# A change to a kernel

A Trainium2 kernel in raw Bass. Each change is traced through the code before it is run; then its result is given, and at the end why.

## The inputs

From the reference program:

~~~python
kernel_name = 'mk_prb_d2_jaxref_r8_a8e5d1'
~~~

The reference program's inputs, by name, type and shape:

~~~text
L0_attn_x: float32 [4, 256, 256]
L0_attn_w_qkv: float32 [256, 6144]
L0_attn_w_gates: float32 [256, 16]
L0_attn_w_out: float32 [2048, 256]
L0_ffn_router_weight: float32 [16, 256]
L0_ffn_e_bias: float32 [16]
L0_ffn_w_up: float32 [16, 256, 128]
L0_ffn_w_down: float32 [16, 128, 256]
L0_ffn_shared_up: float32 [256, 512]
L0_ffn_shared_down: float32 [512, 256]
L1_attn_Wq: float32 [2048, 256]
L1_attn_Wk: float32 [2048, 256]
L1_attn_Wv: float32 [2048, 256]
L1_attn_Wo: float32 [256, 2048]
L1_ffn_router_w: float32 [8, 256]
L1_ffn_gate_w: float32 [8, 704, 256]
L1_ffn_up_w: float32 [8, 704, 256]
L1_ffn_down_w: float32 [8, 256, 704]
~~~

## The kernel

This version passes the check below. Parts that the changes do not touch are left out, as marked.

~~~python
from contextlib import ExitStack
import concourse.bass as bass
from concourse import mybir
F32 = mybir.dt.float32
F32R = mybir.dt.float32r
U32 = mybir.dt.uint32
ALU = mybir.AluOpType
ACT = mybir.ActivationFunctionType
X_AXIS = mybir.AxisListType.X
P = 128
D = 256
KC = D // P
SEQS = 4
TILES = 8
TOK = TILES * P
HALF = TOK // 2
HEADS = 16
PAIRS = HEADS // 2
E0, SHARED, E1 = 16, 4, 8
UNITS = E0 + SHARED
FULL, TAIL = 5, 64
CH = FULL + 1
ROWS = 2 * P
SLOTS = 2 * TOK // ROWS + E1 - 1
JOBS = CH // 2
JOB_COLS = [2 * KC * 2 * P] * (JOBS - 1) + [KC * 2 * P + KC * P]
JOB_AT = [sum(JOB_COLS[:k]) for k in range(JOBS)]
GU = FULL * KC * 2 * P + KC * P
CAP = 50.0
SCALE = float(P) ** -0.5
CLIP = 1024.0
NEG = -1e30
EPS = 1e-5
def bass_two_layers(nc, x_d, const_d, alibi_d, qk_d, v_d, o_d, router_d, up_d, down_d, gu_d, down1_d,
                    route_d, sorted_d, outputs_d, out_d):
    with ExitStack() as ctx:
        def sb(name, shape, dt=F32):
            return ctx.enter_context(nc.sbuf_tensor(name, shape, dt))
        def sem(name):
            return ctx.enter_context(nc.semaphore(name))
        H1 = 2 * 2 * CH * HALF
        parts = sb("parts", [P, H1 + 2 * GU + 2 * CH * D], F32R)
        def region(at, *dims):
            n = 1
            for d in dims:
                n *= d
            names = " ".join(f"a{i}" for i in range(len(dims)))
            sizes = {f"a{i}": d for i, d in enumerate(dims)}
            return parts[:, at:at + n].rearrange(f"p ({names}) -> p {names}", **sizes)
        qk_w = region(0, 2, 2, KC, 2 * P)
        v_w = region(2048, 2, KC, 2 * P)
        h0_p = region(3072, 2, 2, TOK)
        z_p = region(7168, 2, 2, TOK)
        o_w = region(11264, 2, 2, D)
        h1_p = region(0, 2, 2, CH, ROWS)
        gu_w = region(H1, 2, GU)
        down1_w = region(H1 + 2 * GU, 2, CH, D)
        up_w = region(H1, 2, 2, KC, P)
        down_w = region(H1 + 1024, 2, 2, D)
        xn_t = sb("xn_t", [P, 2, KC, TOK], F32R)
        xs_t = xn_t[:, :, :, :].rearrange("p a b c -> p (a b c)")[:, 0:4 * KC * ROWS].rearrange(
            "p (a b c d) -> p a b c d", a=2, b=2, c=KC)
        router_w = sb("router_w", [P, 2, KC, 32], F32R)
        x_sb = sb("x_sb", [P, TILES, D])
# ... lines 65 to 67 left out
        y_back = qk[:, :, :, :].rearrange("p a b t -> p (a b t)").rearrange(
            "p (t c d) -> p t c d", t=TILES, c=2)
# ... lines 70 to 81 left out
        down1_raw = sb("down1_raw", [P, CH * D])
# ... lines 83 to 100 left out
        zeros = gu_raw[:, GU - D:GU]
# ... lines 102 to 126 left out
        weight = small[:, 2, 0:2 * TILES].rearrange("p (c t) -> p c t", c=2)
        groups = sb("groups", [P, TILES, 4])
        choice = sb("choice", [P, TILES, 16])
# ... lines 130 to 135 left out
        psum = ctx.enter_context(nc.psum_tensor("psum", [P, 8, 512], F32))
# ... lines 137 to 146 left out
        route_loaded, zeros_set, zeros_stored = sem("route_loaded"), sem("zeros_set"), sem("zeros_stored")
        selection_ready, placed, placed_read = sem("selection_ready"), sem("placed"), sem("placed_read")
        rows_ready, sorted_rows = sem("rows_ready"), sem("sorted_rows")
        xs_loaded = [sem(f"xs_loaded{s}") for s in range(2)]
        xs_turned, xs_hi, xs_split = sem("xs_turned"), sem("xs_hi"), sem("xs_split")
        y_copied, y_stored = sem("y_copied"), [sem(f"y_stored{s}") for s in range(2)]
        y_loaded = [sem(f"y_loaded{t}") for t in range(TILES)]
        qk_w_hi, qk_w_split = sem("qk_w_hi"), sem("qk_w_split")
        v_w_hi, v_w_split = sem("v_w_hi"), sem("v_w_split")
        o_w_hi, o_w_split = sem("o_w_hi"), sem("o_w_split")
        up_w_hi, up_w_split = sem("up_w_hi"), sem("up_w_split")
        down_w_hi, down_w_split = sem("down_w_hi"), sem("down_w_split")
        gu_w_hi, gu_w_split = sem("gu_w_hi"), sem("gu_w_split")
        down1_w_hi, down1_w_split = sem("down1_w_hi"), sem("down1_w_split")
# ... lines 161 to 177 left out
        gu_done, silu_done, mul_done, hid1_hi, hid1_split = (sem("gu_done"), sem("silu_done"), sem("mul_done"),
                                                             sem("hid1_hi"), sem("hid1_split"))
        down1_done, final = sem("down1_done"), sem("final")
# ... lines 181 to 185 left out
        def _(sp):
# ... lines 187 to 190 left out
            for L in range(2):
                W = 32 if L == 0 else E1
                def load_qk(h, s):
                    sp.dma_start(qk_raw[:, s, :], qk_d[L][h]).then_inc(qk_loaded[s], 16)
                def load_v(p):
                    sp.dma_start(v_raw[:, :], v_d[L][p]).then_inc(v_loaded, 16)
                def load_o(p):
                    sp.dma_start(o_raw[:, :], o_d[L][p]).then_inc(o_loaded, 16)
                def load_alibi(h, s):
                    sp.dma_start(alibi[:, s, :], alibi_d[h]).then_inc(alibi_loaded[s], 16)
# ... lines 201 to 212 left out
                if L == 0:
                    for u in range(2):
                        sp.dma_start(up_raw[:, u, :], up_d[u]).then_inc(up_loaded[u], 16)
                        sp.dma_start(down_raw[:, u, :], down_d[u]).then_inc(down_loaded[u], 16)
                    sp.dma_start(gu_raw[:, TILES * D:TILES * D + 2 * P + 16], route_d).then_inc(route_loaded, 16)
                    sp.wait_ge(zeros_set, 1)
                    with sp.Fori(0, SLOTS * 2) as i:
                        sp.dma_start(sorted_d[bass.ds(i * P, P), :], zeros).then_inc(zeros_stored, 16)
                def next_pair(p, first=False):
                    sp.wait_ge(qk_w_split, 2 * p + (L * HEADS + 1))
                    load_qk(2 * p + 2, 0)
                    sp.wait_ge(v_w_split, p + (L * PAIRS + 1))
                    load_v(p + 1)
                    sp.wait_ge(qk_w_split, 2 * p + (L * HEADS + 2))
                    load_qk(2 * p + 3, 1)
                    if not first:
                        sp.wait_ge(o_w_split, p + L * PAIRS)
                        load_o(p)
                    if L == 1:
                        sp.wait_ge(max_ready, 16 * p + 8)
                        load_alibi(2 * p + 2, 0)
                        sp.wait_ge(max_ready, 16 * p + 16)
                        load_alibi(2 * p + 3, 1)
# ... lines 236 to 247 left out
                else:
                    def load_rows(s, parity):
                        for i in range(2):
                            sp.dma_start(xs[:, parity, i, :],
                                         sorted_d[bass.ds(s * ROWS + i * P, P), :]).then_inc(xs_loaded[parity], 16)
                    def store_outputs(s, parity):
                        sp.wait_ge(y_copied, s + 1)
                        for i in range(2):
                            sp.dma_start(outputs_d[bass.ds(s * ROWS + i * P, P), :],
                                         y_out[:, parity, i, :]).then_inc(y_stored[parity], 16)
                    sp.wait_ge(sorted_rows, 16 * 2 * TILES)
                    for s in range(2):
# ... lines 260 to 265 left out
                            sp.wait_ge(xs_turned, 2 * i + (r + 2))
                            load_rows(2 * i + (r + 3), 1 - r)
                            store_outputs(2 * i + r, r)
                    for s in range(SLOTS - 3, SLOTS):
                        store_outputs(s, s % 2)
            for j in range(4):
                sp.wait_ge(final, 2 * j + 2)
                sp.dma_start(out_d[:, 2 * j:2 * j + 2, :], x_sb[:, 2 * j:2 * j + 2, :]).then_inc(stored, 16)
            sp.wait_ge(stored, 64)
        @block.tensor
        def _(pe):
            def product(out, w, x, first, last):
                nc.tensor.matmul(out, w[1], x[0], start=first, stop=False)
                nc.tensor.matmul(out, w[0], x[1], start=False, stop=False)
                return nc.tensor.matmul(out, w[0], x[0], start=False, stop=last)
            def xn_half(kc, half):
                return tuple(xn_t[:, i, kc, half * HALF:(half + 1) * HALF] for i in range(2))
            def xn_tile(kc, t):
                return tuple(xn_t[:, i, kc, t * P:(t + 1) * P] for i in range(2))
            def turn_xn(L, half):
                if L == 0 and half == 0:
                    pe.wait_ge(const_loaded, 16)
                pe.wait_ge(xn_ready, TILES * L + 4 * half + 4)
                for kc in range(KC):
                    for t in range(4):
                        last = nc.tensor.transpose(psum[:, 2 + 2 * half + kc, t * P:(t + 1) * P],
                                                   xn[L][:, 4 * half + t, kc * P:(kc + 1) * P], ident)
                    last.then_inc(xn_turned, 1)
            def router(L, half):
                W = 32 if L == 0 else E1
                if half == 0:
                    pe.wait_ge(router_split, L + 1)
                for t in range(4 * half, 4 * half + 4):
                    for kc in range(KC):
                        last = product(psum[:, 6, t * W:(t + 1) * W], xn_tile(kc, t),
                                       (router_w[:, 0, kc, 0:W], router_w[:, 1, kc, 0:W]), kc == 0, kc == KC - 1)
                if half == 1:
                    last.then_inc(logits_done, 1)
# ... lines 304 to 361 left out
            def turn_probs(head, first, b):
                pe.wait_ge(probs_ready, 4 * head + (b + 1))
                if not (first and b < 2):
                    pe.wait_ge(turned_copied, 4 * head + (b - 1))
                for c in range(3):
                    last = nc.tensor.transpose(psum[:, prt_bank[b % 2], c * P:(c + 1) * P],
                                               pr[:, b, c * P:(c + 1) * P], ident)
                last.then_inc(turned, 1)
# ... lines 370 to 434 left out
            def attend_last(L):
                for b in range(SEQS):
                    attend(L * HEADS + HEADS - 1, L * PAIRS + PAIRS - 1, 1, b, False)
            def up(u, s, first):
                pe.wait_ge(up_w_split, u + 1)
                for half in range(2):
                    if not first:
                        pe.wait_ge(relu_done, 2 * u + (half - 3))
                    for kc in range(KC):
                        w = tuple(up_w[:, s, i, kc, :] for i in range(2))
                        last = product(psum[:, up_bank[2 * s + half], :], w, xn_half(kc, half), kc == 0, kc == KC - 1)
                    last.then_inc(up_done, 1)
# ... lines 447 to 456 left out
            def down(u, s, first):
                pe.wait_ge(down_w_split, u + 1)
                for j in range(4):
                    down_two(u, s, j, 4 * u + j, first)
            def turn_rows(s, parity, bank):
                pe.wait_ge(xs_loaded[parity], 16 * s + (32 - 16 * parity))
                if isinstance(s, int) and s == 0:
                    pe.wait_ge(scores_read, 8 * HEADS)
                if not (isinstance(s, int) and s < 3):
                    pe.wait_ge(xs_split, s - 1)
                for kc in range(KC):
                    for i in range(2):
                        last = nc.tensor.transpose(psum[:, bank, kc * ROWS + i * P:kc * ROWS + (i + 1) * P],
                                                   xs[:, parity, i, kc * P:(kc + 1) * P], ident)
                last.then_inc(xs_turned, 1)
            def gate_up(s, parity, k):
                n = JOBS * s + k
                bank = 2 * ((JOBS * parity + k) % 2)
                if k == 0:
                    pe.wait_ge(xs_split, s + 1)
                pe.wait_ge(gu_w_split, n + 1)
                if not (isinstance(s, int) and JOBS * s + k < 2):
                    pe.wait_ge(mul_done, n - 1)
                for c in (2 * k, 2 * k + 1):
                    parts_of = 2 if c < FULL else 1
                    for g in range(parts_of):
                        for kc in range(KC):
                            col = c * KC * 2 * P + kc * parts_of * P + g * P
                            last = product(psum[:, up_bank[bank + c % 2], g * ROWS:(g + 1) * ROWS],
                                           (gu_w[:, 0, col:col + P], gu_w[:, 1, col:col + P]),
                                           (xs_t[:, parity, 0, kc, :], xs_t[:, parity, 1, kc, :]),
                                           kc == 0, kc == KC - 1)
                last.then_inc(gu_done, 1)
            def down1(s, parity):
                pe.wait_ge(down1_w_split, s + 1)
                pe.wait_ge(hid1_split, JOBS * s + JOBS)
                if not (isinstance(s, int) and s < 2):
                    pe.wait_ge(y_copied, s - 1)
                for i in range(2):
                    for c in range(CH):
                        h = tuple(h1_p[:, parity, part, c, i * P:(i + 1) * P] for part in range(2))
                        w = tuple(down1_w[:, part, c, :] for part in range(2))
                        last = product(psum[:, down_bank[parity], i * D:(i + 1) * D], h, w, c == 0, c == CH - 1)
                last.then_inc(down1_done, 1)
            def slot(s, parity, more=True):
                gate_up(s, parity, 0)
                if more:
                    turn_rows(s + 1, 1 - parity, 7 - parity)
                gate_up(s, parity, 1)
                down1(s - 1, 1 - parity)
                gate_up(s, parity, 2)
            for L in range(2):
                before = None if L == 0 else (o_added, 4 * PAIRS - 1)
                for half in range(2):
# ... lines 511 to 540 left out
                else:
# ... lines 542 to 547 left out
                    gate_up(0, 0, 2)
                    pe.wait_ge(pad_zero, 2)
                    slot(1, 1)
                    with pe.Fori(1, (SLOTS - 1) // 2) as i:
                        slot(2 * i, 0)
                        slot(2 * i + 1, 1)
                    slot(SLOTS - 1, 0, more=False)
                    down1(SLOTS - 1, 0)
        @block.scalar
        def _(act):
            def hi_part(dst, src):
                return nc.scalar.activation(dst, src, ACT.Copy)
            def split_router(L):
                W = 32 if L == 0 else E1
                act.wait_ge(router_loaded, 16 * (L + 1))
                if L == 1:
                    act.wait_ge(logits_done, 1)
                hi_part(router_w[:, 0, :, 0:W], router_raw[:, :, 0:W]).then_inc(router_hi, 1)
            def split_qk(L, p, s, old):
                head = 2 * p + (L * HEADS + s)
                act.wait_ge(qk_loaded[s], 16 * p + 16 * (L * PAIRS + 1))
                if old:
                    act.wait_ge(qk_done, 4 * head - 4)
                hi_part(qk_w[:, s, 0, :, :].rearrange("p a b -> p (a b)"), qk_raw[:, s, :]).then_inc(qk_w_hi, 1)
            def split_v(L, p, old):
                pair = p + L * PAIRS
                act.wait_ge(v_loaded, 16 * pair + 16)
                if old:
                    act.wait_ge(v_done, 4 * pair)
                hi_part(v_w[:, 0, :, :].rearrange("p a b -> p (a b)"), v_raw[:, :]).then_inc(v_w_hi, 1)
            def split_o(L, p, old):
                pair = p + L * PAIRS
                act.wait_ge(o_loaded, 16 * pair + 16)
                if old:
                    act.wait_ge(o_done, 4 * pair)
                hi_part(o_w[:, 0, :, :].rearrange("p a b -> p (a b)"), o_raw[:, :]).then_inc(o_w_hi, 1)
            def split_up(u, s, old):
                act.wait_ge(up_loaded[s], 8 * u + (16 - 8 * s))
                if old:
                    act.wait_ge(up_done, 2 * u - 2)
                hi_part(up_w[:, s, 0, :, :].rearrange("p a b -> p (a b)"), up_raw[:, s, :]).then_inc(up_w_hi, 1)
            def split_down(u, s, old):
                act.wait_ge(down_loaded[s], 8 * u + (16 - 8 * s))
                if old:
                    act.wait_ge(down_done, 4 * u - 4)
                hi_part(down_w[:, s, 0, :], down_raw[:, s, :]).then_inc(down_w_hi, 1)
            def split_gu(s, k):
                act.wait_ge(gu_loaded[k], 16 * s + 16)
                if not (isinstance(s, int) and s == 0):
                    act.wait_ge(gu_done, JOBS * s + (k - JOBS + 1))
                cols = slice(JOB_AT[k], JOB_AT[k] + JOB_COLS[k])
                hi_part(gu_w[:, 0, cols], gu_raw[:, cols]).then_inc(gu_w_hi, 1)
            def split_down1(s):
                act.wait_ge(down1_loaded, 16 * s + 16)
                if not (isinstance(s, int) and s == 0):
                    act.wait_ge(down1_done, s)
                hi_part(down1_w[:, 0, :, :].rearrange("p a b -> p (a b)"), down1_raw[:, :]).then_inc(down1_w_hi, 1)
            def take_rows(s, parity, bank):
                act.wait_ge(xs_turned, s + 1)
                hi_part(xs_t[:, parity, 0, :, :].rearrange("p c r -> p (c r)"), psum[:, bank, :]).then_inc(xs_hi, 1)
            def copy_turned(head, b):
                act.wait_ge(turned, 4 * head + (b + 1))
                nc.scalar.activation(pr_t[:, b, :], psum[:, prt_bank[b % 2], 0:3 * P],
                                     ACT.Copy).then_inc(turned_copied, 1)
            def softcap(head):
                for b in range(SEQS):
                    act.wait_ge(scores_done, 4 * head + (b + 1))
                    nc.scalar.activation(sc[:, b, :], psum[:, score_bank[b % 2], 0:3 * P], ACT.Tanh,
                                         scale=SCALE / CAP).then_inc(scores_read, 1)
# ... lines 617 to 629 left out
            def take_z(head, pair, s, old):
                for j in range(2):
                    act.wait_ge(z_done, 2 * head + (j + 1))
                    if old and s == 0 and j == 0:
                        act.wait_ge(o_done, 4 * pair)
                    hi_part(z_p[:, s, 0, j * HALF:(j + 1) * HALF], psum[:, z_bank[j], :]).then_inc(z_hi, 1)
            def copy_v(pair, j):
                act.wait_ge(v_done, 4 * pair + (j + 1))
                nc.scalar.activation(v_sb[:, 2 * j:2 * j + 2, :].rearrange("p a b -> p (a b)"),
                                     psum[:, proj_bank[j % 2], :], ACT.Copy).then_inc(v_copied, 1)
            def copy_qk(head, s, turning=None, jobs=range(4)):
                for j in jobs:
                    if turning is not None:
                        copy_turned(turning, j)
                    act.wait_ge(qk_done, 4 * head + (j + 1))
                    nc.scalar.activation(qk[:, s, j % 2, (j // 2) * HALF:(j // 2 + 1) * HALF],
                                         psum[:, proj_bank[j % 2], :], ACT.Copy).then_inc(qk_copied, 1)
            def pair_steps(L, p, first=False, last=False):
                pair = p + L * PAIRS
                def weights0():
                    if not last:
                        split_qk(L, p + 1, 0, True)
                    if not first:
                        split_o(L, p - 1, not (isinstance(p, int) and p == 1))
                def weights1():
                    if not last:
                        split_qk(L, p + 1, 1, True)
                        split_v(L, p + 1, True)
# ... lines 658 to 711 left out
            def unit(u, s, up_old, down_old, more=True):
                if more:
                    split_up(u + 1, 1 - s, up_old)
                act.wait_ge(hid_split, 2 * u)
                hidden(u, s)
                split_down(u, s, down_old)
            def silu(s, parity, k):
                n, at = JOBS * s + k, (JOBS * parity + k) % 2
                act.wait_ge(gu_done, n + 1)
                if not (isinstance(s, int) and JOBS * s + k < 2):
                    act.wait_ge(mul_done, n - 1)
                nc.scalar.activation(gate1[:, at, :, :], psum[:, 2 * at:2 * at + 2, 0:ROWS],
                                     ACT.Silu).then_inc(silu_done, 1)
            def take_hidden(s, parity, k):
                act.wait_ge(mul_done, JOBS * s + (k + 1))
                at = (JOBS * parity + k) % 2
                if k < JOBS - 1:
                    last = hi_part(h1_p[:, parity, 0, 2 * k:2 * k + 2, :], hid1[:, at, :, :])
                else:
                    hi_part(h1_p[:, parity, 0, 2 * k, :], hid1[:, at, 0, :])
                    last = hi_part(h1_p[0:TAIL, parity, 0, FULL, :], hid1[0:TAIL, at, 1, :])
                last.then_inc(hid1_hi, 1)
            def copy_outputs(s, parity):
                act.wait_ge(down1_done, s + 1)
                if not (isinstance(s, int) and s < 2):
                    act.wait_ge(y_stored[parity], 16 * s - 16 * parity)
                nc.scalar.activation(y_out[:, parity, :, :].rearrange("p i d -> p (i d)"),
                                     psum[:, down_bank[parity], :], ACT.Copy).then_inc(y_copied, 1)
            def slot(s, parity, more=True):
                silu(s, parity, 0)
                take_hidden(s - 1, 1 - parity, 2)
                if more:
                    split_gu(s + 1, 0)
                    take_rows(s + 1, 1 - parity, 7 - parity)
                silu(s, parity, 1)
                take_hidden(s, parity, 0)
                if more:
                    split_gu(s + 1, 1)
                copy_outputs(s - 1, 1 - parity)
                silu(s, parity, 2)
                take_hidden(s, parity, 1)
                split_down1(s)
                if more:
                    split_gu(s + 1, 2)
            for L in range(2):
                end = L * HEADS + HEADS - 1
                for half in range(2):
                    act.wait_ge(var_ready, 2 * L + half + 1)
                    tiles = slice(4 * half, 4 * half + 4)
                    nc.scalar.activation(std[:, tiles], var_eps[:, tiles], ACT.Sqrt).then_inc(std_ready, 1)
# ... lines 762 to 792 left out
                else:
# ... lines 794 to 802 left out
                    split_down1(0)
                    split_gu(1, 2)
                    slot(1, 1)
                    with act.Fori(1, (SLOTS - 1) // 2) as i:
                        slot(2 * i, 0)
                        slot(2 * i + 1, 1)
                    slot(SLOTS - 1, 0, more=False)
                    take_hidden(SLOTS - 1, 0, 2)
                    copy_outputs(SLOTS - 1, 0)
        @block.gpsimd
        def _(pool):
            def mask(head, b):
                pool.wait_ge(scores_read, 4 * head + (b + 1))
                blocks = sc[:, b, :].rearrange("p (c k) -> p c k", c=3)[:, 0:3:2, :]
                nc.gpsimd.tensor_tensor(blocks, blocks, future.unsqueeze(1).to_broadcast([P, 2, P]),
                                        ALU.add).then_inc(masked, 1)
            nc.gpsimd.memset(zeros, 0.0).then_inc(zeros_set, 1)
            pool.wait_ge(const_loaded, 16)
            with pool.Fori(0, HEADS) as head:
                for b in range(SEQS):
                    mask(head, b)
            pool.wait_ge(rows_ready, 1)
            pool.wait_ge(zeros_stored, 16 * 2 * SLOTS)
            pool.wait_ge(xn_ready, 2 * TILES)
            for t in range(TILES):
                for choice_no in range(2):
                    nc.gpsimd.indirect_dma_start(sorted_d, bass.IndirectOffsetOnAxis(token_row[:, choice_no, t:t + 1], 0),
                                                 xn[1][:, t, :], None).then_inc(sorted_rows, 16)
                    pool.wait_ge(sorted_rows, 32 * t + (16 * choice_no + 16))
            def gather_gu(s):
                for k in range(JOBS):
                    if s > 0:
                        pool.wait_ge(gu_w_split, JOBS * (s - 1) + k + 1)
                    nc.gpsimd.indirect_dma_start(gu_raw[:, JOB_AT[k]:JOB_AT[k] + JOB_COLS[k]], None, gu_d[k],
                                                 bass.IndirectOffsetOnAxis(weight_row[:, s:s + 1], 0)
                                                 ).then_inc(gu_loaded[k], 16)
            def gather_down(s):
                if s > 0:
                    pool.wait_ge(down1_w_split, s)
                nc.gpsimd.indirect_dma_start(down1_raw[:, :], None, down1_d,
                                             bass.IndirectOffsetOnAxis(weight_row[:, s:s + 1], 0)
                                             ).then_inc(down1_loaded, 16)
            gather_gu(0)
            gather_down(0)
            pool.wait_ge(qk_done, 8 * HEADS)
            for parity in range(2):
                nc.gpsimd.memset(h1_p[TAIL:P, parity, :, FULL, :].bitcast(F32), 0.0).then_inc(pad_zero, 1)
            gather_gu(1)
            for s in range(2, SLOTS):
                gather_gu(s)
                gather_down(s - 1)
            gather_down(SLOTS - 1)
            for parity in range(2):
                pool.wait_ge(y_stored[parity], 32 * ((SLOTS + 1 - parity) // 2))
            for t in range(TILES):
                for choice_no in range(2):
                    nc.gpsimd.indirect_dma_start(y_back[:, t, choice_no, :], None, outputs_d,
                                                 bass.IndirectOffsetOnAxis(token_row[:, choice_no, t:t + 1], 0)
                                                 ).then_inc(y_loaded[t], 16)
        @block.vector
        def _(dve):
            links = [0]
            def link(ins):
                links[0] += 1
                ins.then_inc(dve_chain, 1)
                dve.wait_ge(dve_chain, links[0])
            def lo_part(dst, src, hi):
                return nc.vector.tensor_tensor(dst, src, hi.bitcast(F32), ALU.subtract)
            def split_router(L):
                W = 32 if L == 0 else E1
                dve.wait_ge(router_hi, L + 1)
                lo_part(router_w[:, 1, :, 0:W], router_raw[:, :, 0:W], router_w[:, 0, :, 0:W]).then_inc(router_split, 1)
            def split_qk(L, p, s):
                head = 2 * p + (L * HEADS + s)
                dve.wait_ge(qk_w_hi, head + 1)
                lo_part(qk_w[:, s, 1, :, :].rearrange("p a b -> p (a b)"), qk_raw[:, s, :],
                        qk_w[:, s, 0, :, :].rearrange("p a b -> p (a b)")).then_inc(qk_w_split, 1)
            def split_v(L, p):
                dve.wait_ge(v_w_hi, p + (L * PAIRS + 1))
                lo_part(v_w[:, 1, :, :].rearrange("p a b -> p (a b)"), v_raw[:, :],
                        v_w[:, 0, :, :].rearrange("p a b -> p (a b)")).then_inc(v_w_split, 1)
            def split_o(L, p):
                dve.wait_ge(o_w_hi, p + (L * PAIRS + 1))
                lo_part(o_w[:, 1, :, :].rearrange("p a b -> p (a b)"), o_raw[:, :],
                        o_w[:, 0, :, :].rearrange("p a b -> p (a b)")).then_inc(o_w_split, 1)
            def split_up(u, s):
                dve.wait_ge(up_w_hi, u + 1)
                lo_part(up_w[:, s, 1, :, :].rearrange("p a b -> p (a b)"), up_raw[:, s, :],
                        up_w[:, s, 0, :, :].rearrange("p a b -> p (a b)")).then_inc(up_w_split, 1)
            def split_down(u, s):
                dve.wait_ge(down_w_hi, u + 1)
                lo_part(down_w[:, s, 1, :], down_raw[:, s, :], down_w[:, s, 0, :]).then_inc(down_w_split, 1)
            def split_gu(s, k):
                dve.wait_ge(gu_w_hi, JOBS * s + (k + 1))
                cols = slice(JOB_AT[k], JOB_AT[k] + JOB_COLS[k])
                lo_part(gu_w[:, 1, cols], gu_raw[:, cols], gu_w[:, 0, cols]).then_inc(gu_w_split, 1)
            def split_down1(s):
                dve.wait_ge(down1_w_hi, s + 1)
                lo_part(down1_w[:, 1, :, :].rearrange("p a b -> p (a b)"), down1_raw[:, :],
                        down1_w[:, 0, :, :].rearrange("p a b -> p (a b)")).then_inc(down1_w_split, 1)
            def take_rows(s, parity, bank):
                dve.wait_ge(xs_hi, s + 1)
                lo_part(xs_t[:, parity, 1, :, :].rearrange("p c r -> p (c r)"), psum[:, bank, :],
                        xs_t[:, parity, 0, :, :].rearrange("p c r -> p (c r)")).then_inc(xs_split, 1)
            def variances(L, half):
                tiles = range(4 * half, 4 * half + 4)
                if L == 0:
                    dve.wait_ge(x_loaded[half], 16)
                for t in tiles:
                    if L == 1 and t % 2 == 0:
                        dve.wait_ge(y_added, 4 * (UNITS - 2) + last_jobs.index((UNITS - 1, t // 2)) + 1)
                    last = nc.vector.bn_stats(stats[:, t, :], x_sb[:, t, :])
                link(last)
                for t in tiles:
                    last = nc.vector.bn_aggr(mean_var[:, t, :], stats[:, t, :])
                link(last)
                four = slice(4 * half, 4 * half + 4)
                nc.vector.tensor_scalar(var_eps[:, four], mean_var[:, four, 1], EPS, None,
                                        ALU.add).then_inc(var_ready, 1)
# ... lines 922 to 933 left out
            def split_xn(L, half):
                for kc in range(KC):
                    dve.wait_ge(xn_hi, 4 * L + 2 * half + kc + 1)
                    cols = slice(half * HALF, (half + 1) * HALF)
                    lo_part(xn_t[:, 1, kc, cols], psum[:, 2 + 2 * half + kc, :],
                            xn_t[:, 0, kc, cols]).then_inc(xn_split, 1)
# ... lines 940 to 950 left out
            def router_scores(L):
                W = 32 if L == 0 else E1
# ... lines 953 to 992 left out
            def choose0_rank(t):
                rank_of(choice[:, t:t + 4, :], E0, 4, beats, ties, tri16, rank[:, t:t + 4, :])
            def choose0_weights():
                prob = sig[:, :, 0:E0]
                link(nc.vector.tensor_scalar(rank[:, :, :], rank[:, :, :], 2.0, None, ALU.is_lt))
                link(nc.vector.tensor_tensor(rank[:, :, :], rank[:, :, :], prob, ALU.mult))
                link(nc.vector.tensor_reduce(per_tile[:, 0, :], rank[:, :, :], X_AXIS, ALU.add))
                link(nc.vector.tensor_scalar(per_tile[:, 0, :], per_tile[:, 0, :], 1e-20, None, ALU.add))
                link(nc.vector.reciprocal(per_tile[:, 1, :], per_tile[:, 0, :]))
                link(nc.vector.tensor_tensor(coef[:, :, 0:E0], rank[:, :, :],
                                             per_tile[:, 1, :].unsqueeze(2).to_broadcast([P, TILES, E0]), ALU.mult))
            def choose1():
                rank_of(sig[:, :, 0:E1], E1, TILES, beats1, ties1, tri8, rank[:, :, 0:E1])
                chosen = selected.rearrange("p (t e) -> p t e", e=E1)
                nc.vector.tensor_scalar(chosen, rank[:, :, 0:E1], 2.0, None, ALU.is_lt).then_inc(selection_ready, 1)
                dve.wait_ge(selection_ready, 1)
                link(nc.vector.tensor_tensor(coef[:, :, 0:E1], chosen, sig[:, :, 0:E1], ALU.mult))
            def read_places():
                dve.wait_ge(placed, 1)
                n = TILES * E1
                dve.wait_ge(zeros_stored, 16 * 2 * SLOTS)
                nc.vector.tensor_copy(position, psum[:, score_bank[1], 0:n])
                nc.vector.tensor_copy(count, psum[:, score_bank[1], n:n + E1]).then_inc(placed_read, 1)
                dve.wait_ge(placed_read, 1)
            def choose_rows():
                link(nc.vector.tensor_scalar(used, count, 0.5, None, ALU.is_gt))
                for k in range(1, TOK // ROWS):
# ... lines 1020 to 1050 left out
            def clip_scores(head):
                for b in range(SEQS):
                    dve.wait_ge(scores_done, 4 * head + (b + 1))
                    nc.vector.tensor_scalar(sc[:, b, :], psum[:, score_bank[b % 2], 0:3 * P], -CLIP / SCALE,
                                            CLIP / SCALE, ALU.max, ALU.min).then_inc(scores_read, 1)
# ... lines 1056 to 1077 left out
                def gate_at(b):
                    return sig[:, 2 * b:2 * b + 2, bass.ds(2 * p + (E0 + s), 1)].rearrange("p a b -> p (a b)")
                def add(j):
                    if adding is not None:
                        add_out(adding, j)
# ... lines 1083 to 1097 left out
            def take_z(head, s):
                for j in range(2):
                    dve.wait_ge(z_hi, 2 * head + (j + 1))
                    cols = slice(j * HALF, (j + 1) * HALF)
                    lo_part(z_p[:, s, 1, cols], psum[:, z_bank[j], :], z_p[:, s, 0, cols]).then_inc(z_split, 1)
            def add_out(pair, j):
                dve.wait_ge(o_done, 4 * pair + (j + 1))
                x2 = x_sb[:, 2 * j:2 * j + 2, :].rearrange("p a b -> p (a b)")
                nc.vector.tensor_tensor(x2, psum[:, proj_bank[j % 2], :], x2, ALU.add).then_inc(o_added, 1)
# ... lines 1107 to 1159 left out
            def hidden_lo(u, s):
                for half in range(2):
                    dve.wait_ge(hid_hi, 2 * u + (half + 1))
                    cols = slice(half * HALF, (half + 1) * HALF)
                    lo_part(h0_p[:, s, 1, cols], hid[:, half, :], h0_p[:, s, 0, cols]).then_inc(hid_split, 1)
# ... lines 1165 to 1178 left out
            def add_unit(u):
                for j in range(4):
                    add_two(u, j, 4 * u + j)
            def unit(u, s, more=True):
                if more:
                    split_up(u + 1, 1 - s)
                hidden_lo(u, s)
                split_down(u, s)
                add_unit(u - 1)
            def multiply(s, parity, k):
                n, at = JOBS * s + k, (JOBS * parity + k) % 2
                dve.wait_ge(silu_done, n + 1)
                if not (isinstance(s, int) and JOBS * s + k < 2):
                    dve.wait_ge(hid1_split, n - 1)
                if k < JOBS - 1:
                    last = nc.vector.tensor_tensor(hid1[:, at, :, :], gate1[:, at, :, :],
                                                   psum[:, 2 * at:2 * at + 2, ROWS:2 * ROWS], ALU.mult)
                else:
                    nc.vector.tensor_tensor(hid1[:, at, 0, :], gate1[:, at, 0, :], psum[:, 2 * at, ROWS:2 * ROWS],
                                            ALU.mult)
                    last = nc.vector.tensor_tensor(hid1[0:TAIL, at, 1, :], gate1[0:TAIL, at, 1, :],
                                                   psum[TAIL:2 * TAIL, 2 * at + 1, 0:ROWS], ALU.mult)
                last.then_inc(mul_done, 1)
            def take_hidden(s, parity, k):
                dve.wait_ge(hid1_hi, JOBS * s + (k + 1))
                at = (JOBS * parity + k) % 2
                if k < JOBS - 1:
                    last = lo_part(h1_p[:, parity, 1, 2 * k:2 * k + 2, :], hid1[:, at, :, :],
                                   h1_p[:, parity, 0, 2 * k:2 * k + 2, :])
                else:
                    lo_part(h1_p[:, parity, 1, 2 * k, :], hid1[:, at, 0, :], h1_p[:, parity, 0, 2 * k, :])
                    last = lo_part(h1_p[0:TAIL, parity, 1, FULL, :], hid1[0:TAIL, at, 1, :],
                                   h1_p[0:TAIL, parity, 0, FULL, :])
                last.then_inc(hid1_split, 1)
            def slot(s, parity, more=True):
                multiply(s, parity, 0)
                take_hidden(s - 1, 1 - parity, 2)
                if more:
                    split_gu(s + 1, 0)
                    take_rows(s + 1, 1 - parity, 7 - parity)
                multiply(s, parity, 1)
                take_hidden(s, parity, 0)
                if more:
                    split_gu(s + 1, 1)
                multiply(s, parity, 2)
                take_hidden(s, parity, 1)
                split_down1(s)
                if more:
                    split_gu(s + 1, 2)
            def add_choices(t):
                dve.wait_ge(y_loaded[t], 32)
                link(nc.vector.scalar_tensor_tensor(out=x_sb[:, t, :], in0=y_back[:, t, 0, :],
                                                    scalar=weight[:, 0, t:t + 1], in1=x_sb[:, t, :],
                                                    op0=ALU.mult, op1=ALU.add))
                nc.vector.scalar_tensor_tensor(out=x_sb[:, t, :], in0=y_back[:, t, 1, :],
                                               scalar=weight[:, 1, t:t + 1], in1=x_sb[:, t, :],
                                               op0=ALU.mult, op1=ALU.add).then_inc(final, 1)
            for L in range(2):
                variances(L, 0)
                normalise_x(L, 0)
                if L == 1:
                    for n in range(4, 8):
# ... lines 1241 to 1257 left out
                def add_last_out():
                    for j in range(4):
                        add_out(L * PAIRS + PAIRS - 1, j)
# ... lines 1261 to 1274 left out
                else:
# ... lines 1276 to 1285 left out
                    split_down1(0)
                    split_gu(1, 2)
                    slot(1, 1)
                    with dve.Fori(1, (SLOTS - 1) // 2) as i:
                        slot(2 * i, 0)
                        slot(2 * i + 1, 1)
                    slot(SLOTS - 1, 0, more=False)
                    take_hidden(SLOTS - 1, 0, 2)
                    dve.wait_ge(o_added, 8 * PAIRS)
                    for t in range(TILES):
                        add_choices(t)
def kernel(L0_attn_x, L0_attn_w_qkv, L0_attn_w_gates, L0_attn_w_out, L0_ffn_router_weight, L0_ffn_e_bias,
           L0_ffn_w_up, L0_ffn_w_down, L0_ffn_shared_up, L0_ffn_shared_down, L1_attn_Wq, L1_attn_Wk, L1_attn_Wv,
           L1_attn_Wo, L1_ffn_router_w, L1_ffn_gate_w, L1_ffn_up_w, L1_ffn_down_w):
    import numpy as np
    import concourse.bacc as bacc
    from concourse.bass_utils import run_bass_kernel_spmd
    def a(v):
        return np.asarray(v)
    def chunks(w):
        return w.reshape(KC, P, -1).transpose(1, 0, 2)
    def attention_weights(wq, wk, wv, wo):
        q, k = (chunks(w).reshape(P, KC, HEADS, P).transpose(2, 0, 1, 3) for w in (wq, wk))
        qk = np.concatenate([q, k], axis=3).reshape(HEADS, P, KC * 2 * P)
        v = chunks(wv).reshape(P, KC, PAIRS, 2 * P).transpose(2, 0, 1, 3).reshape(PAIRS, P, KC * 2 * P)
        o = wo.reshape(PAIRS, 2, P, D).transpose(0, 2, 1, 3).reshape(PAIRS, P, 2 * D)
        return qk, v, o
    HD = HEADS * P
# ... lines 1314 to 1322 left out
    def inner(w):
        w = w.transpose(0, 2, 1).reshape(E1, KC, P, -1).transpose(0, 2, 1, 3)
        return w[..., 0:wide].reshape(E1, P, KC, FULL, P).transpose(0, 1, 3, 2, 4), w[..., wide:]
# ... lines 1326 to 1332 left out
    def before(n):
        return np.broadcast_to(np.tril(np.ones((n, n), np.float32), -1).reshape(1, n * n), (P, n * n))
# ... lines 1335 to 1349 left out
    def give(name, array):
        arrays[name] = np.ascontiguousarray(array)
        return nc.dram_tensor(name, arrays[name].shape, F32, kind="ExternalInput").ap()
# ... lines 1353 to 1361 left out
    sorted_d = nc.dram_tensor("sorted_rows", (SLOTS * ROWS, D), F32, kind="Internal").ap()
    outputs_d = nc.dram_tensor("expert_outputs", (SLOTS * ROWS, D), F32, kind="Internal").ap()
    out_d = nc.dram_tensor("out", (P, TILES, D), F32, kind="ExternalOutput").ap()
# ... lines 1365 to 1369 left out
~~~

## The check

Each version is built for the chip and then run in the instruction-level simulator with its race detector on. The run must end, and the outputs must be finite and agree with the reference within bounds. A version can fail by a data race, a semaphore race, a deadlock, NaN or inf, wrong values, a read of memory that it has not written, or a refusal by the build. The simulator fills memory that was never written with NaN and refuses most reads of bytes that still belong to an earlier tile. The race detector takes semaphore waits and drains, with what follows from them, as order. Queue order serves between TensorE's matmuls and transposes, except in the row-tile case below; on another engine it does not order a compute instruction's write after an earlier compute instruction's read, whatever the distance. It also counts as data races, when nothing orders them, two engines on one PSUM bank and 32-partition quadrant, reads included; two matmuls from different row tiles of one tiling mode into one bank and quadrant; and two Pool instructions in which different Q7 cores both read or both write the same 16 partitions, the cores being counted from each operand's start partition. A wait on an engine's compute instruction covers its earlier compute instructions. Most reads of SBUF or PSUM bytes last written under another tensor's name are refused, padding included.

## Change 1, to the kernel above

~~~diff
--- before.py
+++ after.py
@@ -55,6 +55,7 @@
         h1_p = region(0, 2, 2, CH, ROWS)
         gu_w = region(H1, 2, GU)
         down1_w = region(H1 + 2 * GU, 2, CH, D)
+        last_down_w = gu_w[:, :, 0:CH * D].rearrange("p a (c d) -> p a c d", c=CH)
         up_w = region(H1, 2, 2, KC, P)
         down_w = region(H1 + 1024, 2, 2, D)
         xn_t = sb("xn_t", [P, 2, KC, TOK], F32R)
@@ -150,7 +151,7 @@
         xs_loaded = [sem(f"xs_loaded{s}") for s in range(2)]
         xs_turned, xs_hi, xs_split = sem("xs_turned"), sem("xs_hi"), sem("xs_split")
         y_copied, y_stored = sem("y_copied"), [sem(f"y_stored{s}") for s in range(2)]
-        y_loaded = [sem(f"y_loaded{t}") for t in range(TILES)]
+        y_loaded = [[sem(f"y_loaded{choice}_{t}") for t in range(TILES)] for choice in range(2)]
         qk_w_hi, qk_w_split = sem("qk_w_hi"), sem("qk_w_split")
         v_w_hi, v_w_split = sem("v_w_hi"), sem("v_w_split")
         o_w_hi, o_w_split = sem("o_w_hi"), sem("o_w_split")
@@ -218,6 +219,9 @@
                     sp.wait_ge(zeros_set, 1)
                     with sp.Fori(0, SLOTS * 2) as i:
                         sp.dma_start(sorted_d[bass.ds(i * P, P), :], zeros).then_inc(zeros_stored, 16)
+                    for i in range(2):
+                        at_row = (SLOTS - 1) * ROWS + i * P
+                        sp.dma_start(outputs_d[at_row:at_row + P, :], zeros).then_inc(zeros_stored, 16)
                 def next_pair(p, first=False):
                     sp.wait_ge(qk_w_split, 2 * p + (L * HEADS + 1))
                     load_qk(2 * p + 2, 0)
@@ -269,7 +273,7 @@
                     for s in range(SLOTS - 3, SLOTS):
                         store_outputs(s, s % 2)
             for j in range(4):
-                sp.wait_ge(final, 2 * j + 2)
+                sp.wait_ge(final, TILES + 2 * j + 2)
                 sp.dma_start(out_d[:, 2 * j:2 * j + 2, :], x_sb[:, 2 * j:2 * j + 2, :]).then_inc(stored, 16)
             sp.wait_ge(stored, 64)
         @block.tensor
@@ -487,7 +491,7 @@
                                            (xs_t[:, parity, 0, kc, :], xs_t[:, parity, 1, kc, :]),
                                            kc == 0, kc == KC - 1)
                 last.then_inc(gu_done, 1)
-            def down1(s, parity):
+            def down1(s, parity, weights=down1_w):
                 pe.wait_ge(down1_w_split, s + 1)
                 pe.wait_ge(hid1_split, JOBS * s + JOBS)
                 if not (isinstance(s, int) and s < 2):
@@ -495,13 +499,12 @@
                 for i in range(2):
                     for c in range(CH):
                         h = tuple(h1_p[:, parity, part, c, i * P:(i + 1) * P] for part in range(2))
-                        w = tuple(down1_w[:, part, c, :] for part in range(2))
+                        w = tuple(weights[:, part, c, :] for part in range(2))
                         last = product(psum[:, down_bank[parity], i * D:(i + 1) * D], h, w, c == 0, c == CH - 1)
                 last.then_inc(down1_done, 1)
-            def slot(s, parity, more=True):
+            def slot(s, parity):
                 gate_up(s, parity, 0)
-                if more:
-                    turn_rows(s + 1, 1 - parity, 7 - parity)
+                turn_rows(s + 1, 1 - parity, 7 - parity)
                 gate_up(s, parity, 1)
                 down1(s - 1, 1 - parity)
                 gate_up(s, parity, 2)
@@ -551,8 +554,10 @@
                     with pe.Fori(1, (SLOTS - 1) // 2) as i:
                         slot(2 * i, 0)
                         slot(2 * i + 1, 1)
-                    slot(SLOTS - 1, 0, more=False)
-                    down1(SLOTS - 1, 0)
+                    for k in range(JOBS):
+                        gate_up(SLOTS - 1, 0, k)
+                    down1(SLOTS - 2, 1)
+                    down1(SLOTS - 1, 0, last_down_w)
         @block.scalar
         def _(act):
             def hi_part(dst, src):
@@ -597,11 +602,13 @@
                     act.wait_ge(gu_done, JOBS * s + (k - JOBS + 1))
                 cols = slice(JOB_AT[k], JOB_AT[k] + JOB_COLS[k])
                 hi_part(gu_w[:, 0, cols], gu_raw[:, cols]).then_inc(gu_w_hi, 1)
-            def split_down1(s):
+            def split_down1(s, weights=down1_w):
                 act.wait_ge(down1_loaded, 16 * s + 16)
-                if not (isinstance(s, int) and s == 0):
+                if isinstance(s, int) and s == SLOTS - 1:
+                    act.wait_ge(gu_done, JOBS * s + 2)
+                elif not (isinstance(s, int) and s == 0):
                     act.wait_ge(down1_done, s)
-                hi_part(down1_w[:, 0, :, :].rearrange("p a b -> p (a b)"), down1_raw[:, :]).then_inc(down1_w_hi, 1)
+                hi_part(weights[:, 0, :, :].rearrange("p a b -> p (a b)"), down1_raw[:, :]).then_inc(down1_w_hi, 1)
             def take_rows(s, parity, bank):
                 act.wait_ge(xs_turned, s + 1)
                 hi_part(xs_t[:, parity, 0, :, :].rearrange("p c r -> p (c r)"), psum[:, bank, :]).then_inc(xs_hi, 1)
@@ -737,22 +744,30 @@
                     act.wait_ge(y_stored[parity], 16 * s - 16 * parity)
                 nc.scalar.activation(y_out[:, parity, :, :].rearrange("p i d -> p (i d)"),
                                      psum[:, down_bank[parity], :], ACT.Copy).then_inc(y_copied, 1)
-            def slot(s, parity, more=True):
+            def slot(s, parity):
                 silu(s, parity, 0)
                 take_hidden(s - 1, 1 - parity, 2)
-                if more:
-                    split_gu(s + 1, 0)
-                    take_rows(s + 1, 1 - parity, 7 - parity)
+                split_gu(s + 1, 0)
+                take_rows(s + 1, 1 - parity, 7 - parity)
                 silu(s, parity, 1)
                 take_hidden(s, parity, 0)
-                if more:
-                    split_gu(s + 1, 1)
+                split_gu(s + 1, 1)
+                take_hidden(s, parity, 1)
                 copy_outputs(s - 1, 1 - parity)
+                split_down1(s)
                 silu(s, parity, 2)
-                take_hidden(s, parity, 1)
-                split_down1(s)
-                if more:
-                    split_gu(s + 1, 2)
+                split_gu(s + 1, 2)
+            def last_slot(s):
+                silu(s, 0, 0)
+                take_hidden(s - 1, 1, 2)
+                silu(s, 0, 1)
+                take_hidden(s, 0, 0)
+                split_down1(s, last_down_w)
+                silu(s, 0, 2)
+                take_hidden(s, 0, 1)
+                take_hidden(s, 0, 2)
+                copy_outputs(s - 1, 1)
+                copy_outputs(s, 0)
             for L in range(2):
                 end = L * HEADS + HEADS - 1
                 for half in range(2):
@@ -806,9 +821,7 @@
                     with act.Fori(1, (SLOTS - 1) // 2) as i:
                         slot(2 * i, 0)
                         slot(2 * i + 1, 1)
-                    slot(SLOTS - 1, 0, more=False)
-                    take_hidden(SLOTS - 1, 0, 2)
-                    copy_outputs(SLOTS - 1, 0)
+                    last_slot(SLOTS - 1)
         @block.gpsimd
         def _(pool):
             def mask(head, b):
@@ -822,7 +835,7 @@
                 for b in range(SEQS):
                     mask(head, b)
             pool.wait_ge(rows_ready, 1)
-            pool.wait_ge(zeros_stored, 16 * 2 * SLOTS)
+            pool.wait_ge(zeros_stored, 16 * 2 * (SLOTS + 1))
             pool.wait_ge(xn_ready, 2 * TILES)
             for t in range(TILES):
                 for choice_no in range(2):
@@ -852,13 +865,14 @@
                 gather_gu(s)
                 gather_down(s - 1)
             gather_down(SLOTS - 1)
-            for parity in range(2):
-                pool.wait_ge(y_stored[parity], 32 * ((SLOTS + 1 - parity) // 2))
-            for t in range(TILES):
-                for choice_no in range(2):
+            for choice_no in (1, 0):
+                for parity in range(2):
+                    before = SLOTS - choice_no
+                    pool.wait_ge(y_stored[parity], 32 * ((before + 1 - parity) // 2))
+                for t in range(TILES):
                     nc.gpsimd.indirect_dma_start(y_back[:, t, choice_no, :], None, outputs_d,
                                                  bass.IndirectOffsetOnAxis(token_row[:, choice_no, t:t + 1], 0)
-                                                 ).then_inc(y_loaded[t], 16)
+                                                 ).then_inc(y_loaded[choice_no][t], 16)
         @block.vector
         def _(dve):
             links = [0]
@@ -896,10 +910,10 @@
                 dve.wait_ge(gu_w_hi, JOBS * s + (k + 1))
                 cols = slice(JOB_AT[k], JOB_AT[k] + JOB_COLS[k])
                 lo_part(gu_w[:, 1, cols], gu_raw[:, cols], gu_w[:, 0, cols]).then_inc(gu_w_split, 1)
-            def split_down1(s):
+            def split_down1(s, weights=down1_w):
                 dve.wait_ge(down1_w_hi, s + 1)
-                lo_part(down1_w[:, 1, :, :].rearrange("p a b -> p (a b)"), down1_raw[:, :],
-                        down1_w[:, 0, :, :].rearrange("p a b -> p (a b)")).then_inc(down1_w_split, 1)
+                lo_part(weights[:, 1, :, :].rearrange("p a b -> p (a b)"), down1_raw[:, :],
+                        weights[:, 0, :, :].rearrange("p a b -> p (a b)")).then_inc(down1_w_split, 1)
             def take_rows(s, parity, bank):
                 dve.wait_ge(xs_hi, s + 1)
                 lo_part(xs_t[:, parity, 1, :, :].rearrange("p c r -> p (c r)"), psum[:, bank, :],
@@ -1010,7 +1024,7 @@
             def read_places():
                 dve.wait_ge(placed, 1)
                 n = TILES * E1
-                dve.wait_ge(zeros_stored, 16 * 2 * SLOTS)
+                dve.wait_ge(zeros_stored, 16 * 2 * (SLOTS + 1))
                 nc.vector.tensor_copy(position, psum[:, score_bank[1], 0:n])
                 nc.vector.tensor_copy(count, psum[:, score_bank[1], n:n + E1]).then_inc(placed_read, 1)
                 dve.wait_ge(placed_read, 1)
@@ -1210,28 +1224,33 @@
                     last = lo_part(h1_p[0:TAIL, parity, 1, FULL, :], hid1[0:TAIL, at, 1, :],
                                    h1_p[0:TAIL, parity, 0, FULL, :])
                 last.then_inc(hid1_split, 1)
-            def slot(s, parity, more=True):
+            def slot(s, parity):
                 multiply(s, parity, 0)
                 take_hidden(s - 1, 1 - parity, 2)
-                if more:
-                    split_gu(s + 1, 0)
-                    take_rows(s + 1, 1 - parity, 7 - parity)
+                split_gu(s + 1, 0)
+                take_rows(s + 1, 1 - parity, 7 - parity)
                 multiply(s, parity, 1)
                 take_hidden(s, parity, 0)
-                if more:
-                    split_gu(s + 1, 1)
-                multiply(s, parity, 2)
+                split_gu(s + 1, 1)
                 take_hidden(s, parity, 1)
                 split_down1(s)
-                if more:
-                    split_gu(s + 1, 2)
-            def add_choices(t):
-                dve.wait_ge(y_loaded[t], 32)
-                link(nc.vector.scalar_tensor_tensor(out=x_sb[:, t, :], in0=y_back[:, t, 0, :],
-                                                    scalar=weight[:, 0, t:t + 1], in1=x_sb[:, t, :],
-                                                    op0=ALU.mult, op1=ALU.add))
-                nc.vector.scalar_tensor_tensor(out=x_sb[:, t, :], in0=y_back[:, t, 1, :],
-                                               scalar=weight[:, 1, t:t + 1], in1=x_sb[:, t, :],
+                multiply(s, parity, 2)
+                split_gu(s + 1, 2)
+            def last_slot(s):
+                multiply(s, 0, 0)
+                take_hidden(s - 1, 1, 2)
+                multiply(s, 0, 1)
+                take_hidden(s, 0, 0)
+                split_down1(s, last_down_w)
+                take_hidden(s, 0, 1)
+                multiply(s, 0, 2)
+                take_hidden(s, 0, 2)
+            def add_choice(choice_no, t):
+                dve.wait_ge(y_loaded[choice_no][t], 16)
+                if choice_no == 0:
+                    dve.wait_ge(final, t + 1)
+                nc.vector.scalar_tensor_tensor(out=x_sb[:, t, :], in0=y_back[:, t, choice_no, :],
+                                               scalar=weight[:, choice_no, t:t + 1], in1=x_sb[:, t, :],
                                                op0=ALU.mult, op1=ALU.add).then_inc(final, 1)
             for L in range(2):
                 variances(L, 0)
@@ -1289,11 +1308,11 @@
                     with dve.Fori(1, (SLOTS - 1) // 2) as i:
                         slot(2 * i, 0)
                         slot(2 * i + 1, 1)
-                    slot(SLOTS - 1, 0, more=False)
-                    take_hidden(SLOTS - 1, 0, 2)
+                    last_slot(SLOTS - 1)
                     dve.wait_ge(o_added, 8 * PAIRS)
-                    for t in range(TILES):
-                        add_choices(t)
+                    for choice_no in (1, 0):
+                        for t in range(TILES):
+                            add_choice(choice_no, t)
 def kernel(L0_attn_x, L0_attn_w_qkv, L0_attn_w_gates, L0_attn_w_out, L0_ffn_router_weight, L0_ffn_e_bias,
            L0_ffn_w_up, L0_ffn_w_down, L0_ffn_shared_up, L0_ffn_shared_down, L1_attn_Wq, L1_attn_Wk, L1_attn_Wv,
            L1_attn_Wo, L1_ffn_router_w, L1_ffn_gate_w, L1_ffn_up_w, L1_ffn_down_w):
~~~

### Trace

1. The hunks, in order.
- `last_down_w` is a view of `gu_w[:, :, 0:CH * D]`.
- `y_loaded` becomes two lists of eight semaphores.
- SP stores zeros into the last 256 rows of `outputs_d`, on `zeros_stored`.
- The output waits become `TILES + 2 * j + 2`.
- PE `down1` takes a weights argument. PE's tail becomes three `gate_up`, then `down1` of 13 and of 14.
- ACT `split_down1` gets a branch for the last slot. ACT `slot` is reordered and `last_slot` is added.
- Both `zeros_stored` totals become `16 * 2 * (SLOTS + 1)`.
- Pool gathers choice 1 before choice 0, each with its own `y_stored` threshold.
- DVE `split_down1`, `slot` and `last_slot` mirror ACT. `add_choice` replaces `add_choices`.

2. Sizes. `SLOTS` = 2048/256 + 7 = 15, so the last slot is 14, parity 0. `JOB_COLS` = 1024, 1024, 768 and `JOB_AT` = 0, 1024, 2048, with `GU` = 2816. `CH * D` = 1536, so `last_down_w` covers all of job 0's columns and half of job 1's in each part. Job 2 starts at 2048 and is untouched. The view splits a contiguous dimension, and both its writers and its reader stay inside `parts`.

3. Does the write into `last_down_w` overtake a matmul? ACT waits `gu_done` for `JOBS * s + 2` = 44, meaning `gate_up(14,0,1)` has completed and, through it, job 42. PE may be running `gate_up(14,0,2)`, which reads columns from 2048 up. DVE writes the low part after `down1_w_hi` 15, which follows that ACT write. DVE's earlier reads and writes of these columns were covered when PE waited for `gu_w_split`. No overlap remains.

4. Does the ordinary slot still move, say at s = 5 (parity 1)?
- PE: `gate_up` 15, turn 6, `gate_up` 16, `down1(4)`, `gate_up` 17.
- `down1(4)` needs `down1_w_split` 5, `hid1_split` 15 and `y_copied` 3. DVE's `take_hidden(4,..,2)` early in slot 5 gives 15.
- ACT `take_hidden(5,1,1)` needs `mul_done` 17, from DVE's `multiply(5,1,1)`, which precedes DVE's wait for that hi part.
- ACT `copy_outputs(4)` needs `down1_done` 5. `split_down1(5)` needs the same and `down1_loaded` 96.
- Pool's `gather_gu(6)` asks `gu_w_split` up to 18, reached at the end of slot 4. `gather_down(5)` asks `down1_w_split` 5, also from slot 4.
- `silu(5,1,2)` needs `gu_done` 18, behind `down1(4)` on PE.
Every wait has an earlier source.

5. Buffers under the new order. `multiply(s,..,2)` overwrites `hid1` at the index of job 0 and waits `hid1_split` for 3s + 1, which covers DVE's read. The preceding `hid1_hi` wait covers ACT's. `silu` waits `mul_done` n - 1 before reusing `gate1`. Writes into `h1_p[parity]` come after `gu_done` 3s + 2 or an ACT signal behind it, and PE had finished `down1(s - 2)` before that gate job. `down1_w` is still guarded by `down1_done` s in slots 1 to 13.

6. The tail.
- PE: job 42 asks `mul_done` 41, `gu_w_split` 43 and `xs_split` 15. Job 43 asks 42 and 44. Job 44 asks 43 and 45. All splits came from slot 13.
- `down1(13,1)` asks `down1_w_split` 14, `hid1_split` 42 and `y_copied` 12. `down1(14,0)` asks 15, 45 and 13.
- ACT order: silu 43, hidden 42, silu 44, hidden 43, `split_down1`, silu 45, hidden 44, hidden 45, copies.
- DVE `multiply` 45 needs `silu_done` 45 and `hid1_split` 43, and precedes `take_hidden` 45, whose hi part needs `mul_done` 45.
- The copies need `y_stored[1]` 192 (slots 1 to 11) and `y_stored[0]` 224 (slots 0 to 12). SP's last stores are 12, 13 and 14; the loop header before them is left out.
No cycle appears.

7. Zero stores. SP now issues 30 + 2 DMAs, total 512, and both waits ask 16 * 2 * 16 = 512. The source `zeros` is `gu_raw` columns 2560 to 2815; `gather_gu` overwrites it after Pool's wait. The later real store of slot 14 is reached only through `y_copied` 15, whose chain passes DVE's `zeros_stored` wait. The zero stores are ordered before it.

8. Final sums. `add_choice(1,t)` raises `final` from 1 to 8. `add_choice(0,t)` waits t + 1, so its read and write of `x_sb[:, t]` are ordered. SP asks 10, 12, 14 and 16, which include choice 0 of the needed tiles. Each `y_loaded` semaphore receives one DMA of 16, and the two gathers write different parts of `y_back`.

9. The early gather. For choice 1, `before` = 14, so the waits are `y_stored[0]` 32 * 7 = 224 and `y_stored[1]` 32 * 7 = 224. That covers slots 0 to 13. For choice 0 they are 256 and 224. Can slot 14's increments meet the first 224? No: its store follows `copy_outputs(14,0)`, which itself waits 224. The semaphore is sound.

10. What do the choice 1 gathers read? Their source is `outputs_d` whole, indexed by `token_row[:, 1, t:t + 1]`. At the same time SP may issue `outputs_d[14 * 256 + i * 128 ...]` for slot 14; Pool waits for nothing from that store until its choice 0 waits. So any read in rows 3584 to 3839 is unordered with that write. Whether choice 1's indices can name those rows depends on `choose_rows` and `place_tokens`, left out. If choice 1 is the lower expert's row, its values would be right.

11. Does the check take a gather as its actual rows or as its whole source? Two printed facts bear on it. Pool waits on `sorted_rows` after every single scatter, at 32t + 16 and 32t + 32, although the scattered token rows should be distinct. That serialisation fits a destination counted whole. The added zero store writes exactly slot 14's rows, which the early gather would need only if the whole source must have been written, or if indices can reach it. Under whole-source counting, the gather of choice 1 and SP's slot 14 store are two accesses to the same DRAM bytes with no wait between them. The Trainium skill's page on DMA says nothing orders DMAs across the 16 engines and only the completion semaphore does ("DMA: Bandwidth & Descriptors"), so queues do not close it.

12. Weighing. The on-chip reordering, the alias over `gu_w`, the counts and the tail all close. The remaining exposure is the read of `outputs_d` before slot 14 has been stored. If the detector resolves actual rows and choice 1 never lies in slot 14, the version passes. If it counts the source whole, a data race comes first. The serialised scatters lean toward the latter, so the forecast is a data race on `outputs_d`, with moderate confidence.

Verdict before the run: it fails with a data race (chance of passing: 42 in 100).

### Result

The version passed the check.

## Why change 1 passed

A near version failed with a semaphore race:

~~~text
SemaphoreRace: Pool (I-5090) increments semaphore 134:y_loaded0 from 16 to 32 and is not ordered after DVE (I-6846)'s wait for it >= 16, which can be met by Pool (I-5064) (incremented it to 16) and also by this update: on hardware the wait may pass after either.
~~~

From that version to this one:

~~~diff
--- before.py
+++ after.py
@@ -152,5 +152,5 @@
         xs_turned, xs_hi, xs_split = sem("xs_turned"), sem("xs_hi"), sem("xs_split")
         y_copied, y_stored = sem("y_copied"), [sem(f"y_stored{s}") for s in range(2)]
-        y_loaded = [sem(f"y_loaded{t}") for t in range(TILES)]
+        y_loaded = [[sem(f"y_loaded{choice}_{t}") for t in range(TILES)] for choice in range(2)]
         qk_w_hi, qk_w_split = sem("qk_w_hi"), sem("qk_w_split")
         v_w_hi, v_w_split = sem("v_w_hi"), sem("v_w_split")
@@ -873,5 +873,5 @@
                     nc.gpsimd.indirect_dma_start(y_back[:, t, choice_no, :], None, outputs_d,
                                                  bass.IndirectOffsetOnAxis(token_row[:, choice_no, t:t + 1], 0)
-                                                 ).then_inc(y_loaded[t], 16)
+                                                 ).then_inc(y_loaded[choice_no][t], 16)
         @block.vector
         def _(dve):
@@ -1247,5 +1247,5 @@
                 take_hidden(s, 0, 2)
             def add_choice(choice_no, t):
-                dve.wait_ge(y_loaded[t], 32 - 16 * choice_no)
+                dve.wait_ge(y_loaded[choice_no][t], 16)
                 if choice_no == 0:
                     dve.wait_ge(final, t + 1)
~~~

The change splits the return gather into two passes, `for choice_no in (1, 0):`, and DVE consumes choice 1 while choice 0 may still be in flight. The easiest place to break is the count on which DVE wakes.

In the near version both gathers of a tile raised one `y_loaded[t]`, and DVE waited `32 - 16 * choice_no`, which is 16 for choice 1. The message names that pair: Pool's second increment takes `y_loaded0` from 16 to 32, and nothing orders it after DVE's wait for 16 or after the first gather's increment. The rule, from the message, is that a wait may be met by either update when the later one is ordered neither after the wait nor after the increment that the wait counts. The Trainium skill's page "DMA: Bandwidth & Descriptors" gives the chip side: engines finish independently, so increments of two DMAs on one semaphore can mix and 16 need not mean that the first has landed.

In this version the gather ends with `.then_inc(y_loaded[choice_no][t], 16)` and DVE waits `dve.wait_ge(y_loaded[choice_no][t], 16)`. Each semaphore receives one DMA, so 16 is its full count.

The other exposure is the choice 1 gather from `outputs_d` beside slot 14's store. The run reported no race there; likely the gathered rows never lie in slot 14. The skill's rule for a safe read, waiting on the store's semaphore, is met for slots 0 to 13 by the two waits for 224.

The trace in hindsight. Step 11 went wrong. It took Pool's wait after every scatter, and the added zero store, as signs that the detector counts an indirect operand whole, and forecast a race on `outputs_d`. Neither line shows that. The wait `pool.wait_ge(sorted_rows, 32 * t + (16 * choice_no + 16))` concerns scatters into `sorted_d`, not gathers. The threshold `before = SLOTS - choice_no` states the design: choice 1 needs only slots 0 to 13. Why choice 1 never needs slot 14 rests on `choose_rows`, which is left out, so step 10 was right to leave it as an "if". Step 12 carried step 11's reading into the forecast, and the verdict was wrong with it.

Step 8 reached the deciding fact, "Each `y_loaded` semaphore receives one DMA of 16", but as an aside; it never asked what a shared semaphore would have done.

Step 5 says PE had finished `down1(s - 2)` before gate job 3s + 1; PE's order supports this. The counts in steps 6, 7 and 9 (192, 224, 512, 256) recount correctly.

To carry over. When one wait for several DMAs is split so that a consumer starts after the first, check that every semaphore waited on at a partial count receives no other DMA's increment that is ordered neither after that wait nor after the increments it counts; and do not infer how a checker treats an indirect DMA from the waits that a kernel happens to contain.
